# A change to a kernel

A Trainium2 kernel in raw Bass. Each change is traced through the code before it is run; then its result is given, and at the end why.

## The inputs

From the reference program:

~~~python
kernel_name = 'mk_flamingo_gated_d2_seqx_r8_045f1e'
~~~

The reference program's inputs, by name, type and shape:

~~~text
x: float32 [4, 256, 256]
ctx_1024: float32 [4, 1601, 128]
g_xattn: float32 [2]
g_ffn: float32 [2]
L0_xattn_Wq: float32 [256, 256]
L0_xattn_bq: float32 [256]
L0_xattn_Wk: float32 [128, 256]
L0_xattn_bk: float32 [256]
L0_xattn_Wv: float32 [128, 256]
L0_xattn_bv: float32 [256]
L0_xattn_Wkv_dca: float32 [128, 512]
L0_xattn_bkv_dca: float32 [512]
L0_xattn_qn_w: float32 [16]
L0_xattn_qn_b: float32 [16]
L0_xattn_kn_w: float32 [16]
L0_xattn_kn_b: float32 [16]
L0_xattn_kn_dca_w: float32 [16]
L0_xattn_kn_dca_b: float32 [16]
L0_xattn_Wo: float32 [256, 256]
L0_xattn_bo: float32 [256]
L0_ffn_gate_w: float32 [256, 32]
L0_ffn_w_gate: float32 [32, 256, 96]
L0_ffn_w_up: float32 [32, 256, 96]
L0_ffn_w_down: float32 [32, 96, 256]
L1_xattn_Wq: float32 [256, 2048]
L1_xattn_Wk: float32 [128, 2048]
L1_xattn_Wv: float32 [128, 2048]
L1_xattn_Wo: float32 [2048, 256]
L1_xattn_gq: float32 [128]
L1_xattn_gk: float32 [128]
L1_ffn_Wr: float32 [64, 256]
L1_ffn_router_bias: float32 [64]
L1_ffn_affinity: float32 [64, 4]
L1_ffn_te_W1: float32 [128, 256]
L1_ffn_te_b1: float32 [128]
L1_ffn_te_W2: float32 [4, 128]
L1_ffn_te_b2: float32 [4]
L1_ffn_Wg: float32 [64, 256, 64]
L1_ffn_Wu: float32 [64, 256, 64]
L1_ffn_Wd: float32 [64, 64, 256]
L1_ffn_Sg: float32 [2, 256, 256]
L1_ffn_Su: float32 [2, 256, 256]
L1_ffn_Sd: float32 [2, 256, 256]
~~~

## The kernel

This version passes the check below. Parts that the changes do not touch are left out, as marked.

~~~python
from contextlib import ExitStack
import numpy as np
import concourse.bass as bass
from concourse import mybir
F32 = mybir.dt.float32
F32R = mybir.dt.float32r
BF16 = mybir.dt.bfloat16
ALU = mybir.AluOpType
ACT = mybir.ActivationFunctionType
AX = mybir.AxisListType.X
P = 128
B, SQ, D = 4, 256, 256
KV, C = 1601, 128
NT = B * SQ // P
KD = D // P
# ... lines 16 to 23 stand in the diff
KMAIN = KV - DCA
KREST = KMAIN - P * (KT - 1)
DROW = P // 2
KC = P * (KT - 1)
HG = 4
NG = H0 // HG
SCALE0 = D0 ** -0.5
# ... lines 31 to 53 left out
def primed(count):
    return count + PRIME
class Steps:
    def __init__(self, eng, sem):
        self.eng, self.sem, self.n, self.i, self.per = eng, sem, 0, None, 0
    def did(self, ins):
        ins.then_inc(self.sem, 1)
        self.n += 1
    def wait(self):
        self.eng.wait_ge(self.sem, self.n if self.i is None else self.i * self.per + self.n)
    def do(self, ins):
        self.did(ins)
        self.wait()
# ... lines 67 to 101 left out
MISC = misc_numbers()
def program(nc, a, out, stages=4):
    ctx = ExitStack()
    with ctx:
        def sem(name):
            return ctx.enter_context(nc.semaphore(name))
        def sb(name, shape, dt=F32, scope=ctx):
            return scope.enter_context(nc.sbuf_tensor("s_" + name, shape, dt))
        ps = ctx.enter_context(nc.psum_tensor("ps", [P, 8, 512], F32))
        x = sb("x", [P, NT, D])
        xn = sb("xn", [P, NT, D])
        xnT = sb("xnT", [P, KD, NT * P])
        ident = sb("ident", [P, P])
        ones = sb("ones", [P, 8])
        tg = sb("tg", [P, 4])
# ... lines 117 to 120 left out
        gatew = sb("gatew", [P, KD, E0])
        unit_rows = sb("unit_rows", [2, P])
        xm = sb("xm", [P, KD, B])
        sa = ExitStack()
        wq0 = sb("wq0", [P, KD, D], scope=sa)
        wkv0 = sb("wkv0", [P, 2 * D], scope=sa)
        wdca0 = sb("wdca0", [P, 2 * D], scope=sa)
        wo0 = sb("wo0", [P, KD, D], scope=sa)
# ... lines 129 to 134 stand in the diff
        bsm = sb("bsm", [P, 32], scope=sa)
        ctxT0 = sb("ctxT0", [P, KC + 2 * P], scope=sa)
        qn = sb("qn", [P, NT, H0, D0], scope=sa)
        kx = sb("kx", [P, KT, H0, D0], scope=sa)
        vg = sb("vg", [P, 2, KT + 1, H0 * (D0 + 1) + D0 - 1], scope=sa)
        qd = sb("qd", [P, TB * H0 // 2, COPIES, 2 * D0], scope=sa)
        s1 = sb("s1", [P, KT * H0 + TB * H0], scope=sa)
        s2 = sb("s2", [P, KT * H0 + TB * H0], scope=sa)
        kf = sb("kf", [P, 2, HALF], scope=sa)
        kst = sb("kst", [P, 2, KT * P], F32R, scope=sa)
        kT0 = sb("kT0", [P, NG, 2, KT * P], F32R, scope=sa)
        qz = sb("qz", [P, 2, 2, 2 * SQ], F32R, scope=sa)
        p0 = sb("p0", [P, 4, HG * SQ], scope=sa)
# ... lines 148 to 217 left out
        qq1 = sb("qq1", [P, 2, H1 * SQ], F32R, scope=se)
        se.close()
        acc1 = xn
        WGU, WD, WGUS, WDS, XT = zip(experts0, experts1)
        w0s = nc.dram_tensor("w0s", (E0, NT * P), F32, kind="Internal").ap()
        w1s = nc.dram_tensor("w1s", (E1, NT * P), F32, kind="Internal").ap()
# ... lines 224 to 230 stand in the diff
            "kcol_loaded pad_zeroed vg_ones q0_made q0_read bound_sq bound_root bound0_ready "
            "wkv_loaded w0_centered w1_centered misc_made misc_read k_squared k_sq_read k_var k_std k_inverse k_scaled k_scaled_rest q_scaled qz_ready kst_ready "
            "kT_landed00 kT_landed01 kT_landed10 kT_landed11 kT_landed20 kT_landed21 kT_landed30 kT_landed31 wq_centered kf_made scores0 probs0 pv0 o0_read "
            "ctx_made cx_turned cxT_act y0_made x_updated gate_loaded rows_made share_made "
            "logits_made aff_made r_shifted r_exp sel_ready pos_made w_ready w_turned wT_ready "
            "xm_ready te_made te_gelu tl_made tl_shifted tl_exp td_ready td_turned tdT_ready "
# ... lines 237 to 246 left out
        def act_std(act, k, cols=slice(0, NT), half=0):
            act.wait_ge(s.ln_var, TURN_LN[k] + half + 1)
            nc.scalar.activation(lnr[:, cols], lnv[:, cols], ACT.Sqrt).then_inc(s.ln_std, 1)
        def act_take(act, k, half, chunks=(0,)):
            for c in chunks:
                act.wait_ge(s.ln_turned, 16 * k + 8 * half + 4 * (c + 1))
                nc.scalar.copy(xnT[:, c, half * HALF:(half + 1) * HALF], ps[:, turn_bank(k, half, c), :]).then_inc(s.xnT_act, 1)
# ... lines 254 to 263 stand in the diff
            nc.scalar.copy(XT[k // 2][:, 0, :, n], xnT[:, :, n]).then_inc(s.xT_hi, 1)
        def act_silu(act, u0, i, j, q0):
            act.wait_ge(s.g_made, at(u0, i, 4, j + 1))
            if q0 is None:
                act.wait_ge(s.h_made, primed(at(u0, i, 4, j)))
            else:
                act.wait_ge(s.h1_made, primed(at(q0, i, 4, j)))
                if i is None or j == 0:
                    act.wait_ge(s.h_made, primed(u0))
            nc.scalar.activation(sg[:], ps[:, 4, :], ACT.Silu).then_inc(s.silu_made, 1)
        def act_high(act, u0, i, j):
            act.wait_ge(s.h_made, primed(at(u0, i, 4, j + 1)))
            act.wait_ge(s.down_done, primed(at(u0 + (2 if u0 >= 2 * U0 else 1), i, 4, j - 1)))
            nc.scalar.copy(hs[:, j % 2, 0, :], hw[:, j % 2, :]).then_inc(s.hs_hi, 1)
# ... lines 278 to 281 left out
        def act_keep(act, f):
            act.wait_ge(s.down_done, primed(2 * U0 + 1 if f == 0 else 2 + 2 * U0 + 8 + E1))
            nc.scalar.copy(yT[:, 2:4, :], ps[:, 2:4, :]).then_inc(s.yT_act, 1)
# ... lines 285 to 288 left out
        def slot_free(eng, b, hp, t):
            old, back = (t - 4, 0) if 4 <= t < KT - 1 else (t + 8, 1) if t < 4 else (t, 1)
            eng.wait_ge(s.summed, primed(at((KT - 1) * 8 * b, hp, KT - 1, max(old, 1) - (KT - 1) * back)))
            if old in SPLIT1:
                eng.wait_ge(s.p_lo, primed(at(len(SPLIT1) * 8 * b, hp, len(SPLIT1), SPLIT1.index(old) + 1 - len(SPLIT1) * back)))
            else:
                eng.wait_ge(s.pv1, primed(at(KT * 8 * b, hp, KT, old + 1 - KT * back)))
        def pair_free(eng, b, hp, t):
            n = SPLIT1.index(t) - RING1
            old, back = (SPLIT1[n], 0) if n >= 0 else (SPLIT1[n + len(SPLIT1)], 1)
            eng.wait_ge(s.pv1, primed(at(KT * 8 * b, hp, KT, old + 1 - KT * back)))
# ... lines 300 to 340 left out
        def pe_down(pe, u0, i, j, loaded):
# ... lines 342 to 346 left out
            for k in range(KD):
# ... lines 348 to 351 left out
        def pe_turn_back(pe, f):
            for half in range(2):
                pe.wait_ge(s.yT_act if half else s.yT_kept, f + 1)
                for t in range(4):
                    for k in range(KD):
                        ins = nc.tensor.transpose(ps[:, 6 - 2 * half + t // 2, (t % 2) * D + k * P:(t % 2) * D + (k + 1) * P],
                                                  yT[:, 2 * half + k, t * P:(t + 1) * P], ident[:])
                ins.then_inc(s.y_turned, 1)
# ... lines 360 to 365 stand in the diff
                return p0[:, c, 0:n]
            return xnT[:, c % 2, 0:n]
        def landed(g, part):
            return ((s.kT_landed00, s.kT_landed01), (s.kT_landed10, s.kT_landed11),
                    (s.kT_landed20, s.kT_landed21), (s.kT_landed30, s.kT_landed31))[g][part]
        def group_of(ap, g):
            return ap[:, :, g * HG:(g + 1) * HG, :]
        block = ctx.enter_context(nc.Block())
# ... lines 374 to 381 left out
        def _(sp):
            for name in PRIMED:
                sp.sem_inc(S[name], PRIME)
            def load_ctx0(b):
                sp.dma_start(ctxT0[:, 0:KC], a["ctxT"][b][:, 0:KC]).then_inc(s.ctxT0_loaded, 16)
                sp.dma_start(ctxT0[:, KC:KC + KREST], a["ctxT"][b][:, KC:KMAIN]).then_inc(s.ctxT0_loaded, 16)
                sp.dma_start(ctxT0[:, KC + P + DROW:KC + P + DROW + DCA], a["ctxT"][b][:, KMAIN:KV]).then_inc(s.ctxT0_loaded, 16)
            sp.dma_start(wkv0[:], a["Wkv0"]).then_inc(s.wkv_loaded, 16)
            sp.dma_start(x[:], xf).then_inc(s.x_loaded, 16)
            sp.wait_ge(s.pad_zeroed, 1)
            load_ctx0(0)
            for dst, src in ((bkv0[:, 0, :], a["bkv0"][:, 0, :]), (wdca0[:], a["Wdca0"]),
                             (bkv0[0:DROW, 1, :], a["bkv0"][0:DROW, 0, :]), (bkv0[DROW:P, 1, :], a["bkv0"][DROW:P, 1, :]),
                             (wq0[:], a["L0_xattn_Wq"].rearrange("(k p) n -> p k n", p=P)), (bq0[:], a["bq0"])):
                sp.dma_start(dst, src).then_inc(s.w0_loaded, 16)
            for j, (name, row, first) in enumerate((("qnw", 0, 0), ("qnw", 1, 0), ("knwb", 0, 0), ("knwb", 1, 0))):
                sp.dma_start(wcol[:, j:j + 1], a[name][0, row, first:first + P].rearrange("(p o) -> p o", o=1)).then_inc(s.kcol_loaded, 16)
            for row in range(2):
                for k in range(2):
                    sp.dma_start(wcol[k * 64:k * 64 + 64, 4 + row:5 + row],
                                 a["knwb"][0, row, KT * HG * D0:KT * HG * D0 + 64].rearrange("(p o) -> p o", o=1)).then_inc(s.kcol_loaded, 16)
            for dst, src in ((bnd[:], a["bnd"]), (bo0[:], a["bo0"]),
                             (wo0[:], a["L0_xattn_Wo"].rearrange("(k p) n -> p k n", p=P))):
                sp.dma_start(dst, src).then_inc(s.small0_loaded, 16)
            sp.dma_start(tg[:], a["gates"]).then_inc(s.gates_loaded, 16)
            sp.dma_start(gatew[:], a["L0_ffn_gate_w"].rearrange("(k p) n -> p k n", p=P)).then_inc(s.gate_loaded, 16)
            def place_keys(b, half):
                for part, cols in enumerate((slice(0, 8 * P), slice(8 * P, KT * P))):
                    sp.wait_ge(s.kst_ready, 4 * b + 2 * half + part + 1)
                    for g in (2 * half, 2 * half + 1):
                        if b and part == 0:
                            sp.wait_ge(s.scores0, primed(STEPS0 * (b - 1) + KT * (g + 1)))
                        for i in range(2):
                            r = 64 * (g % 2) + 32 * i
                            for k in range(COPIES):
                                sp.dma_start(kT0[32 * k:32 * k + 32, g, i, cols].bitcast(F32),
                                             kst[r:r + 32, k % 2, cols].bitcast(F32)).then_inc(landed(g, part), 16)
            sp.wait_ge(s.misc_made, MISC["proj", 0, KT - 1] + 1)
            load_ctx0(1)
# ... lines 421 to 426 stand in the diff
            def unit0(i, m, split):
                slot, w = m % 2, s.wslot1 if m % 2 else s.wslot0
                if split is not None:
                    sp.wait_ge(s.wd_split, split)
                for de, c, n, r in PIECES0[m % 3]:
# ... lines 432 to 435 left out
            def shares0(i, m, free):
                slot, w = m % 2, s.bslot1 if m % 2 else s.bslot0
                if free is not None:
# ... lines 439 to 446 left out
            def load_router():
                for dst, src in ((wr1[:], a["WrT"].rearrange("(k p) n -> p k n", p=P)),
# ... lines 449 to 451 left out
                    sp.dma_start(dst, src).then_inc(s.router_loaded, 16)
            if stages < 2:
                return store(sp)
            sp.wait_ge(s.misc_made, MISC["keys", B - 1, 1, 3] + 1)
# ... lines 456 to 459 left out
            for dst, src in ((stage[:, 0:H1 * D1], a["L1_xattn_Wk"]), (wvT1, a["WvT1"]),
# ... lines 461 to 464 left out
                sp.dma_start(dst, src).then_inc(s.w1_loaded, 16)
# ... lines 466 to 493 left out
            def shared(j, slot, split):
                i, cols = j // 2, slice(j % 2 * P, (j % 2 + 1) * P)
# ... lines 496 to 498 left out
                for k, src in enumerate((a["L1_ffn_Sg"][i, :, cols], a["L1_ffn_Su"][i, :, cols])):
                    sp.dma_start(WGU[1][:, slot, k, :, :], src.rearrange("(k p) n -> p k n", p=P)).then_inc(w, 16)
                sp.dma_start(WD[1][:, slot, :], a["L1_ffn_Sd"][i, cols, :]).then_inc(w, 16)
# ... lines 502 to 527 left out
        def _(pool):
# ... lines 529 to 545 left out
            pool.sem_inc(s.vg_ones, 1)
            pool.wait_ge(s.q0_read, 4)
            for b in range(B):
# ... lines 549 to 551 left out
                if b:
                    pool.wait_ge(s.misc_made, MISC["query", b - 1, NG - 1] + 1)
                pairs = qn[:, TB * b:TB * b + TB].rearrange("p t (n h) d -> p (t n) (h d)", h=2)
                g_.tensor_copy(qd[:], pairs.unsqueeze(2).to_broadcast([P, TB * H0 // 2, COPIES, 2 * D0])).then_inc(s.q_scaled, 1)
                r = s1[:, 0:KT * H0].rearrange("p (t h) -> p t h", h=H0)
                for g in (2, 3):
                    g_.tensor_tensor(group_of(kx, g), group_of(kx, g),
                                     r[:, :, g * HG:(g + 1) * HG].unsqueeze(3).to_broadcast([P, KT, HG, D0]),
                                     ALU.mult).then_inc(s.k_scaled_rest, 1)
# ... lines 561 to 566 left out
            pool.wait_ge(s.misc_made, MISC["keys", B - 1, 1, 3] + 1)
# ... lines 568 to 572 left out
            def stream_rest(f, half):
                pool.wait_ge(s.xT_hi, 2 * f + half + 1)
                n = slice(half * HALF, (half + 1) * HALF)
                g_.tensor_tensor(XT[f][:, 1, :, n], xnT[:, :, n], XT[f][:, 0, :, n].bitcast(F32), ALU.subtract).then_inc(s.xT_lo, 1)
            def split_weights(f, slot, loaded, upped, downed):
# ... lines 578 to 583 left out
                g_.tensor_tensor(gus[1], gu, gus[0].bitcast(F32), ALU.subtract).then_inc(s.w_split, 1)
# ... lines 585 to 588 left out
                g_.tensor_tensor(ds[1], d, ds[0].bitcast(F32), ALU.subtract).then_inc(s.wd_split, 1)
# ... lines 590 to 605 left out
            g_.tensor_tensor(wk1[:, 1, :], stage[:, 0:H1 * D1], wk1[:, 0, :].bitcast(F32), ALU.subtract).then_inc(s.wk_lo, 1)
# ... lines 607 to 609 left out
            for tt in range(NT):
                if tt % TB == 0:
                    pool.wait_ge(s.ctx_kept, 2 * (tt // TB) + 1)
                    st = stage[:, KV:].rearrange("p (t c) -> p t c", c=C)
                    g_.tensor_tensor(ctx1[:, 1], st[:, 0:KT - 1, :], ctx1[:, 0].bitcast(F32), ALU.subtract).then_inc(s.ctx_low, 1)
                pool.wait_ge(s.q1_scale, tt + 1)
                for h in (slice(0, H1 // 2), slice(H1 // 2, H1)):
                    g_.tensor_tensor(q1[:, h, :], q1[:, h, :], rq1[:, 1, h].unsqueeze(2).to_broadcast([P, H1 // 2, D1]),
                                     ALU.mult).then_inc(s.q1_normed, 1)
                if tt == 0:
                    pool.wait_ge(s.m1_read, 4)
                    n = slice(0, H1 * D // 2)
                    g_.tensor_tensor(m1[:, 1, n], m1w[:], m1[:, 0, n].bitcast(F32), ALU.subtract).then_inc(s.m1_rest, 1)
# ... lines 623 to 627 left out
            for slot in range(2):
# ... lines 629 to 634 left out
                g_.tensor_tensor(gus[1], gu, gus[0].bitcast(F32), ALU.subtract).then_inc(s.w_split, 1)
            for slot in range(2):
                beside(slot + 5)
                d, ds = WD[1][:, slot, :], [WDS[1][:, slot, part, :] for part in range(2)]
                me.do(g_.tensor_tensor(ds[0], d, ones[:, 0:1].to_broadcast(list(d.shape)), ALU.mult))
                g_.tensor_tensor(ds[1], d, ds[0].bitcast(F32), ALU.subtract).then_inc(s.wd_split, 1)
            stream_rest(1, 1)
            for j in range(2):
                split_weights(1, j, base + 96, m0 + j + 1, m0 + j + 3)
            with pool.Fori(0, E1 // 4) as i:
                me.enter(i, 4)
                for slot in range(2):
                    split_weights(1, slot, i * 96 + (base + 96 + 96), i * 4 + (m0 + 2 * (2 * NSH + slot) - 4), i * 4 + (m0 + 2 * (2 * NSH + slot - 1)))
# ... lines 648 to 654 stand in the diff
                if b:
                    act.wait_ge(s.k_sq_read, primed(4 * b + c - 1))
                to = squares(b, c)
                if c < 3:
                    nc.scalar.activation(to, kx[:, 4 * c:4 * c + 4].rearrange("p t h d -> p (t h d)"), ACT.Square).then_inc(s.k_squared, 1)
                else:
                    act.wait_ge(s.q0_read, 4 if b else 1)
                    nc.scalar.activation(to[:, 0:D], kx[:, KT - 1].rearrange("p h d -> p (h d)"), ACT.Square).then_inc(s.act_steps, 1)
                    nc.scalar.activation(to[:, D:], qn[:, TB * b:TB * b + TB].rearrange("p t h d -> p (t h d)"),
                                         ACT.Square).then_inc(s.k_squared, 1)
            def key_std(b):
# ... lines 666 to 689 stand in the diff
                    act.wait_ge(s.scores0, primed(n + 1))
                    act.wait_ge(s.pv0, primed(n - 3))
                    col = 26 if step % KT == KT - 1 else 24
                    nc.scalar.activation(p0[:, n % 4, :], ps[:, 2 * (n % 3):2 * (n % 3) + 2, :].rearrange("p a n -> p (a n)"),
                                         ACT.Exp, bias=bsm[:, col:col + 1], scale=SCALE0).then_inc(s.probs0, 1)
                    if b < B - 1:
                        if step in SQUARE:
                            square(b + 1, SQUARE.index(step))
                        if step == ROOT:
# ... lines 699 to 705 stand in the diff
                nc.scalar.activation(re[:, tiles, 0:E0], rl[:, tiles, 0:E0], ACT.Exp).then_inc(s.r_exp, 1)
            act_std(act, 1, slice(0, 4), 0)
            act_take(act, 1, 0, (0, 1))
            act_std(act, 1, slice(4, 8), 1)
            act_split(act, 1, 0)
            shares_exp(0)
            act_take(act, 1, 1)
            act_split(act, 1, 1)
            shares_exp(1)
            def keep_gates(half):
                act.wait_ge(s.w_turned, half + 1)
                nc.scalar.copy(wtf[0:E0, half * HALF:(half + 1) * HALF], ps[0:E0, 7 - half, :]).then_inc(s.wT_ready, 1)
# ... lines 718 to 727 left out
            nc.scalar.copy(wk1[:, 0, :], stage[:, 0:H1 * D1]).then_inc(s.wk_hi, 1)
            act_keep(act, 0)
            nc.scalar.activation(rq1[0:1, 1, 0:1], ones[0:1, 0:1], ACT.Sqrt).then_inc(s.act_steps, 1)
            for j in range(8):
                n = slice(2 * D * j, 2 * D * (j + 1))
                act.wait_ge(s.m1_made, j + 1)
                nc.scalar.copy(m1[:, 0, n], ps[:, j % 4, :]).then_inc(s.m1_hi, 1)
                if j == 3:
                    act_std(act, 2)
                if j < 4:
                    nc.scalar.copy(m1w[:, n], ps[:, j % 4, :]).then_inc(s.m1_read, 1)
            for half in range(2):
                act_take(act, 2, half)
            for b in range(B):
                act.wait_ge(s.ctx1_loaded0, 16 * (b + 1))
                act.wait_ge(s.scores1, primed(KT * 8 * b))
                nc.scalar.copy(ctxT1[:, 0, 0:KV], stage[:, 0:KV]).then_inc(s.ctxT_hi, 1)
# ... lines 745 to 747 left out
                nc.scalar.copy(ctx1[:, 0], st[:, 0:KT - 1, :]).then_inc(s.ctx_kept, 1)
                nc.scalar.copy(ctxw[0:ROWS1[-1], 0, :], st[0:ROWS1[-1], KT - 1, :]).then_inc(s.ctx_kept, 1)
                def take_queries(tt, j):
# ... lines 751 to 756 left out
                    nc.scalar.copy(q1[:, 4 * j:4 * j + 4, :].rearrange("p h d -> p (h d)"), ps[:, bank, :]).then_inc(s.q1_read, 1)
                    nc.scalar.activation(q1T[:, 4 * j:4 * j + 4, :].rearrange("p h n -> p (h n)"), ps[:, bank, :],
                                         ACT.Square).then_inc(s.q1_read, 1)
                def split_products(tt, j):
                    act.wait_ge(s.qq_made, 4 * tt + j + 1)
                    nc.scalar.copy(qq_out(0, j, tt % TB), ps[:, 4 + j, :].rearrange("p (h n) -> p h n", h=4)).then_inc(s.qq_hi, 1)
# ... lines 763 to 785 left out
                nc.scalar.activation(rq1[0:1, 1, 0:1], ones[0:1, 0:1], ACT.Exp).then_inc(s.act_steps, 1)
# ... lines 787 to 790 left out
                def take_sums(hp):
                    act.wait_ge(s.pv1, primed(at(KT * 8 * b, hp, KT, 0)))
                    nc.scalar.copy(oT1[:, 0, :], ps[:, 4, :]).then_inc(s.o1_hi, 1)
                def exponentials(hp, first):
                    k = KT * 8 * b
                    for t in range(KT):
# ... lines 797 to 799 left out
                        for j in range(2):
                            ins = nc.scalar.activation(p1[0:r, SLOT1[t], j, :], ps[0:r, BANK1[t], j * SQ:(j + 1) * SQ], ACT.Exp,
                                                       bias=g1[0:r, 3:4], scale=rk_col(t, hp, j, r))
# ... lines 803 to 805 left out
                        if t in HI_ACT:
                            pair_free(act, b, hp, t)
                            act.wait_ge(s.probs1, primed(at(k, hp, KT, t + 1)))
                            nc.scalar.copy(ps1[:, SPLIT1.index(t) % RING1, 0, :], p1[:, SLOT1[t], :, :].rearrange("p a n -> p (a n)")).then_inc(s.p_hi, 1)
# ... lines 810 to 825 left out
            nc.scalar.activation(h1t[:], ps[:, 6, 0:B], ACT.Gelu, bias=teb1[:, 0:1], scale=1.0 / SQ).then_inc(s.te_gelu, 1)
# ... lines 827 to 831 left out
            nc.scalar.activation(re[:], re[:], ACT.Exp).then_inc(s.r_exp, 1)
            act_ffn(act, u0, None, range(3, 8), None)
            with act.Fori(0, E1 // 4) as i:
                act_ffn(act, u0 + 8, i, range(4), u0)
            act_keep(act, 1)
        @block.tensor
# ... lines 838 to 844 stand in the diff
                    pe.wait_ge(s.ctxT0_loaded, 48 * (b + 1))
                if b == 0 and t == KT - 1:
                    pe.wait_ge(s.w1_centered, 1)
                bank_free(m)
                to = ps[:, misc_bank(m), :]
                ins = nc.tensor.matmul(to, ctxT0[:, P * t:P * t + P], wkv0[:], start=True, stop=t < KT - 1)
                if t == KT - 1:
                    ins = nc.tensor.matmul(to, ctxT0[:, KC + P:KC + 2 * P], wdca0[:], start=False, stop=True)
                ins.then_inc(s.misc_made, 1)
            def project_queries(t):
                for k in range(KD):
                    ins = nc.tensor.matmul(ps[:, t // 2, (t % 2) * D:(t % 2 + 1) * D], xnT[:, k, t * P:(t + 1) * P],
                                           wq0[:, k, :], start=k == 0, stop=k == KD - 1)
                if t % 2:
                    ins.then_inc(s.q0_made, 1)
            def turn_queries(b, g):
# ... lines 861 to 867 left out
                ins.then_inc(s.misc_made, 1)
            def turn_keys(b, half, c):
# ... lines 870 to 876 left out
                ins.then_inc(s.misc_made, 1)
            def turn_ctx(c):
# ... lines 879 to 883 left out
                ins.then_inc(s.misc_made, 1)
            def turn_sums(b, g):
# ... lines 886 to 890 left out
                ins.then_inc(s.misc_made, 1)
# ... lines 892 to 954 left out
            pe.wait_ge(s.small0_loaded, 16 * 3)
            pe.wait_ge(s.misc_read, primed(MISC["ctx", 1] + 1))
# ... lines 957 to 964 left out
            pe.wait_ge(s.cxT_act, KD)
# ... lines 966 to 1045 left out
            for b in range(B):
# ... lines 1047 to 1071 left out
                for q, u, n in key_tiles(b):
# ... lines 1073 to 1091 left out
                    product(ps[0:ROWS1[u], n % 4, :], ctx_cols(u),
                            lambda part: wk1[:, part, q * 512:(q + 1) * 512]).then_inc(s.k1_made, 1)
# ... lines 1094 to 1100 left out
                def scores1(hp, t):
                    if t < KT - 1:
                        pe.wait_ge(s.probs1, primed(hp * KT + (k0 + (t - 2 if t >= 3 else t - 3))))
                    product(ps[0:ROWS1[t], BANK1[t], :], ctx_cols(t),
                            lambda part: qq1[:, part, bass.ds(hp * (2 * SQ), 2 * SQ)]).then_inc(s.scores1, 1)
# ... lines 1106 to 1226 left out
        def _(dve):
# ... lines 1228 to 1238 left out
            def variance(tiles):
                me.wait()
                cols = slice(tiles[0], tiles[-1] + 1)
                v.tensor_scalar(lnv[:, cols], mv[:, cols, 1], 1e-5, None, ALU.add).then_inc(s.ln_var, 1)
# ... lines 1243 to 1245 left out
            def apply_std(k, tiles, half):
                cols = slice(tiles[0], tiles[-1] + 1)
                dve.wait_ge(s.ln_std, TURN_LN[k] + half + 1)
                me.do(v.reciprocal(lnv[:, cols], lnr[:, cols]))
                for t in tiles:
                    v.tensor_scalar(xn[:, t, :], x[:, t, :], mv[:, t, 0:1], lnv[:, t:t + 1],
                                    ALU.subtract, ALU.mult).then_inc(s.ln_done, 1)
            def take_half(k, j):
                dve.wait_ge(s.ln_turned, 16 * k + 8 * (j + 1))
                v.tensor_copy(xnT[:, 1, j * HALF:(j + 1) * HALF], ps[:, turn_bank(k, j, 1), :]).then_inc(s.xnT_dve, 1)
            def take_turned(k):
                for j in range(2):
                    take_half(k, j)
            def bc(ap, n):
                return ap.unsqueeze(2).to_broadcast([ap.shape[0], ap.shape[1], n])
# ... lines 1261 to 1280 stand in the diff
                        (wq0[:].rearrange("p k (h d) -> p (k h) d", d=D0), KD * H0),
                        (bq0[:].rearrange("p (h d) -> p h d", d=D0), H0)]
            starts = np.cumsum([0] + [n for _, n in centered])
            def center(js, done):
# ... lines 1285 to 1294 stand in the diff
            dve.wait_ge(s.wkv_loaded, 16)
            center((0,), s.w0_centered)
            dve.wait_ge(s.x_loaded, 16)
            statistics(range(NT))
            normalize(0)
            dve.wait_ge(s.w0_loaded, 16 * 6)
            center((1, 2), s.w1_centered)
            def bounds():
                dve.wait_ge(s.bound_root, 1)
                pair = bsm[:, 12:18].rearrange("p (n two) -> p n two", two=2)
                root = bsm[:, 6:12].rearrange("p (n two) -> p n two", two=2)
                me.do(v.scalar_tensor_tensor(out=bsm[:, 18:21], in0=pair[:, :, 0], scalar=float(D0) ** 0.5, in1=root[:, :, 1],
                                             op0=ALU.mult, op1=ALU.add))
                me.do(v.tensor_scalar(bsm[:, 22:24], bsm[:, 19:21], bsm[:, 18:19], SCALE0, ALU.mult, ALU.mult))
                me.do(v.tensor_scalar(bsm[:, 22:24], bsm[:, 22:24], EXP_ROOM, 0.0, ALU.subtract, ALU.max))
                me.do(v.tensor_scalar(bsm[:, 24:26], bsm[:, 22:24], -1.0, None, ALU.mult))
                me.did(v.tensor_copy(bsm[0:DROW, 26:27], bsm[0:DROW, 24:25]))
                v.tensor_copy(bsm[DROW:P, 26:27], bsm[DROW:P, 25:26]).then_inc(s.bound0_ready, 1)
# ... lines 1313 to 1322 left out
            def bound_squares():
                dve.wait_ge(s.small0_loaded, 16 * 3)
                me.do(v.tensor_tensor(on0[:, 0:6, :], bnd[:], bnd[:], ALU.mult))
                v.tensor_reduce(bsm[:, 0:6], on0[:, 0:6, :], AX, ALU.add).then_inc(s.bound_sq, 1)
                me.do(v.tensor_reduce(bsm[:, 12:18], bnd[:], AX, ALU.max, apply_absolute_value=True))
            KQ = KT * H0
            def sum_squares(b, c):
                dve.wait_ge(s.k_squared, 4 * b + c + 1)
                to = s2[:, 4 * H0 * c:4 * H0 * (c + 1)] if c < 3 else s2[:, 12 * H0:]
                v.tensor_reduce(to, squares(b, c).rearrange("p (m d) -> p m d", d=D0), AX, ALU.add).then_inc(s.k_sq_read, 1)
            def key_variance(b):
                dve.wait_ge(s.k_sq_read, primed(4 * (b + 1)))
                v.tensor_scalar(s2[:], s2[:], 1.0 / D0, 1e-6, ALU.mult, ALU.add).then_inc(s.k_var, 1)
            def scale_keys(b, g):
                r = s1[:, 0:KQ].rearrange("p (t h) -> p t h", h=H0)[:, :, g * HG:(g + 1) * HG]
                v.tensor_tensor(group_of(kx, g), group_of(kx, g), r.unsqueeze(3).to_broadcast([P, KT, HG, D0]),
                                ALU.mult).then_inc(s.k_scaled, 1)
            def inverse_std(b):
# ... lines 1341 to 1344 left out
                v.reciprocal(s1[:], s2[:]).then_inc(s.k_inverse, 1)
                dve.wait_ge(s.k_inverse, b + 1)
            def take_queries(j):
                dve.wait_ge(s.q0_made, j + 1)
                v.tensor_tensor(qn[:, 2 * j:2 * j + 2, :, :].rearrange("p t h d -> p t (h d)"),
                                ps[:, j, :].rearrange("p (t n) -> p t n", t=2),
                                bq0[:].unsqueeze(1).to_broadcast([P, 2, D]), ALU.add).then_inc(s.q0_read, 1)
            def read_keys(b, half, c):
                m = MISC["keys", b, half, c]
                if c in (0, 2) and b + half:
                    for g in (2 - 2 * half, 3 - 2 * half):
                        dve.wait_ge(landed(g, c // 2), 32 * COPIES * (b + half))
                n, part = (HALF, 1) if c < 3 else (P, 2)
                if b + half:
                    dve.wait_ge(s.qz_ready, NG * b + (1 + (c == 3) if half else (c >= 2)))
                    dve.wait_ge(s.misc_made, m + 1)
                    f = kf[:, c % 2, 0:n]
                    for j in range(part):
                        cols = slice(j * n // part, (j + 1) * n // part)
                        ins = v.tensor_scalar(f[:, cols], ps[:, misc_bank(m), cols], wcol[:, 2 + 2 * j:3 + 2 * j], wcol[:, 3 + 2 * j:4 + 2 * j],
                                              ALU.mult, ALU.add)
                        if j < part - 1:
                            me.did(ins)
                    ins.then_inc(s.misc_read, 1)
                    dve.wait_ge(s.misc_read, primed(m + 1))
# ... lines 1370 to 1378 stand in the diff
                else:
                    me.did(ins)
            def read_queries(b, g):
                m = MISC["query", b, g]
# ... lines 1383 to 1389 stand in the diff
                src = ps[0:r, misc_bank(m), :].rearrange("p (i n) -> p i n", i=2)
                me.did(v.tensor_scalar(kf[0:r, :, 0:SQ], src, wcol[0:r, 6:7], wcol[0:r, 7:8], ALU.mult, ALU.add))
                v.tensor_scalar(kf[0:r, :, SQ:], src, wcol[0:r, 8:9], wcol[0:r, 9:10], ALU.mult, ALU.add).then_inc(s.misc_read, 1)
                dve.wait_ge(s.misc_read, primed(m + 1))
                q = qz[:, g % 2]
                me.do(v.tensor_copy(q[0:r], kf[0:r]))
                v.tensor_tensor(q[64:r], kf[64:r], q[64:r].bitcast(F32), ALU.subtract).then_inc(s.qz_ready, 1)
# ... lines 1397 to 1399 left out
            def read_sums(b, g):
                m = MISC["sums", b, g]
                dve.wait_ge(s.misc_made, m + 1)
                o = ps[:, MISCBANK, :].rearrange("p (n d) -> p n d", d=2 * D0)
                me.do(v.reciprocal(rd0[:], o[:, :, D0]))
                v.tensor_tensor(on0[:], o[:, :, 0:D0], bc(rd0[:], D0), ALU.mult).then_inc(s.misc_read, 1)
                dve.wait_ge(s.misc_read, primed(m + 1))
                v.tensor_tensor(xn[:, TB * b:TB * b + TB, g * HG * D0:(g + 1) * HG * D0].rearrange("p t (h d) -> p t h d", d=D0),
                                on0[:, 0:2 * HG, :].rearrange("p (t h) d -> p t h d", t=TB),
                                on0[:, 2 * HG:4 * HG, :].rearrange("p (t h) d -> p t h d", t=TB), ALU.add).then_inc(s.ctx_made, 1)
# ... lines 1410 to 1424 stand in the diff
                if t == 9:
                    columns()
                    bound_squares()
                if t == 11:
                    sum_squares(0, 1)
            take_queries(0)
            sum_squares(0, 2)
            sum_squares(0, 3)
            key_variance(0)
            for j in range(1, 4):
                take_queries(j)
# ... lines 1436 to 1445 stand in the diff
                if b:
                    read_sums(b - 1, 3)
                read_keys(b, 1, 1)
                read_keys(b, 1, 2)
                read_queries(b, 1)
                read_keys(b, 1, 3)
# ... lines 1452 to 1508 left out
            def ffn_product(u0, i, j, q0, first=None):
                n = slice((j % 2) * HALF, (j % 2 + 1) * HALF)
                dve.wait_ge(s.silu_made, at(u0, i, 4, j + 1))
                if q0 is not None:
# ... lines 1513 to 1517 left out
                    v.tensor_tensor(hh[:], sg[:], wB[:, j // 2, n], ALU.mult).then_inc(s.h1_made, 1)
# ... lines 1519 to 1521 left out
                v.tensor_tensor(hw[:, j % 2, :], sg[:] if q0 is None else hh[:], ps[:, 5, :], ALU.mult).then_inc(s.h_made, 1)
            def ffn_low(u0, i, j):
                dve.wait_ge(s.hs_hi, primed(at(u0, i, 4, j + 1)))
                v.tensor_tensor(hs[:, j % 2, 1, :], hw[:, j % 2, :], hs[:, j % 2, 0, :].bitcast(F32),
                                ALU.subtract).then_inc(s.hs_lo, 1)
# ... lines 1527 to 1534 left out
            def gates(half):
                tiles = slice(4 * half, 4 * half + 4)
# ... lines 1537 to 1540 left out
                v.tensor_tensor(rl[:, tiles, 0:E0], rr[:, tiles, 0:E0], bc(rsm[:, 0, tiles], E0), ALU.subtract).then_inc(s.r_shifted, 1)
            def select(half):
                tiles = range(4 * half, 4 * half + 4)
                cols = slice(tiles[0], tiles[-1] + 1)
# ... lines 1545 to 1562 left out
            def admit(half):
                cols = slice(4 * half, 4 * half + 4)
# ... lines 1565 to 1567 left out
                v.scalar_tensor_tensor(out=wf, in0=ps[:, 7 - half, 4 * half * E0:4 * (half + 1) * E0].rearrange("p (t e) -> p t e", t=4),
                                       scalar=float(CAP), in1=wf, op0=ALU.is_lt, op1=ALU.mult).then_inc(s.w_ready, 1)
            def first_unit(half):
                dve.wait_ge(s.share_made, half + 1)
                v.tensor_copy(wB[:, 0, half * HALF:(half + 1) * HALF], ps[:, 7 - half, :]).then_inc(s.bslot0, 16)
# ... lines 1573 to 1597 left out
            for j in range(4, 8):
                n = slice(2 * D * j, 2 * D * (j + 1))
                dve.wait_ge(s.m1_hi, j + 1)
                v.tensor_tensor(m1[:, 1, n], ps[:, j % 4, :], m1[:, 0, n].bitcast(F32), ALU.subtract).then_inc(s.m1_low, 1)
            for b in range(B):
# ... lines 1603 to 1610 left out
                v.tensor_tensor(ctxT1[:, 1, 0:KV], stage[:, 0:KV], ctxT1[:, 0, 0:KV].bitcast(F32), ALU.subtract).then_inc(s.ctxT_lo, 1)
                if b == 0:
# ... lines 1613 to 1618 left out
                    v.tensor_scalar(g1[:, 3:4], g1[:, 3:4], 0.0, -1.0, ALU.max, ALU.mult).then_inc(s.bound1_ready, 1)
                def low_products(tt, j):
# ... lines 1621 to 1623 left out
                    v.tensor_tensor(qq_out(1, j, tt % TB), ps[:, 4 + j, :].rearrange("p (h n) -> p h n", h=4),
                                    qq_out(0, j, tt % TB).bitcast(F32), ALU.subtract).then_inc(s.qq_read, 1)
                for q, u, n in key_tiles(b):
                    tt = TB * b + q // 2
                    if q % 2 == 0 and u == 0:
                        dve.wait_ge(s.q1_read, 8 * (tt + 1))
                        me.do(v.tensor_reduce(rq1[:, 1, :], q1T[:], AX, ALU.add))
                        v.tensor_scalar(rq1[:, 0, :], rq1[:, 1, :], 1.0 / D1, 1e-5, ALU.mult, ALU.add).then_inc(s.q1_var, 1)
                    dve.wait_ge(s.k1_squared, n + 1)
                    r = ROWS1[u]
                    v.tensor_reduce(rk1[0:r, u, 4 * q:4 * q + 4], ksq1[0:r, n % KSQ, :].rearrange("p (h d) -> p h d", h=4),
                                    AX, ALU.add).then_inc(s.k1_reduced, 1)
# ... lines 1636 to 1644 left out
                    if q % 2 == 0 and 9 <= u < 11:
                        for j in (2 * (u - 9), 2 * (u - 9) + 1):
                            dve.wait_ge(s.q1_turned, 4 * tt + j + 1)
                            v.tensor_scalar(q1T[:, 4 * j:4 * j + 4, :].rearrange("p h n -> p (h n)"), ps[:, 4 + j, :],
                                            g1[:, 2:3], None, ALU.mult).then_inc(s.q1T_ready, 1)
# ... lines 1650 to 1652 left out
                v.tensor_scalar(rk1[:], rk1[:], 1.0 / D1, 1e-5, ALU.mult, ALU.add).then_inc(s.k1_var, 1)
# ... lines 1654 to 1677 left out
                def low_sums(hp):
                    dve.wait_ge(s.o1_hi, at(8 * b, hp, 1, 0))
                    v.tensor_tensor(oT1[:, 1, :], ps[:, 4, :], oT1[:, 0, :].bitcast(F32), ALU.subtract).then_inc(s.o1_read, 1)
                def weights(hp, first):
# ... lines 1682 to 1684 left out
                    def split(t):
                        hi, lo = (ps1[:, SPLIT1.index(t) % RING1, part, :] for part in range(2))
                        if t in HI_DVE:
                            pair_free(dve, b, hp, t)
                            v.tensor_copy(hi, whole(t)).then_inc(s.p_hid, 1)
# ... lines 1690 to 1692 left out
                        v.tensor_tensor(lo, whole(t), hi.bitcast(F32), ALU.subtract).then_inc(s.p_lo, 1)
                    def add(t):
                        r = ROWS1[t]
                        if t == 1:
                            dve.wait_ge(s.den_made, primed(at(8 * b, hp, 1, 0)))
                            v.tensor_tensor(dsum[:], whole(0), whole(1), ALU.add).then_inc(s.summed, 1)
                        else:
                            dve.wait_ge(s.summed, primed(at(s0, hp, KT - 1, t - 1)))
                            v.tensor_tensor(dsum[0:r, :], dsum[0:r, :], whole(t)[0:r, :], ALU.add).then_inc(s.summed, 1)
# ... lines 1702 to 1719 left out
                if b == B - 1:
                    dve.wait_ge(s.xT_hi, 3)
                    n = slice(0, HALF)
                    v.tensor_tensor(XT[1][:, 1, :, n], xnT[:, :, n], XT[1][:, 0, :, n].bitcast(F32), ALU.subtract).then_inc(s.xT_lo, 1)
# ... lines 1724 to 1835 left out
~~~

## The check

Each version is built for the chip and then run in the instruction-level simulator with its race detector on. The run must end, and the outputs must be finite and agree with the reference within bounds. A version can fail by a data race, a semaphore race, a deadlock, NaN or inf, wrong values, a read of memory that it has not written, or a refusal by the build. The simulator fills memory that was never written with NaN and refuses most reads of bytes that still belong to an earlier tile.

## Change 1, to the kernel above

~~~diff
--- before.py
+++ after.py
@@ -16,8 +16,8 @@
 TB = SQ // P
 KT = -(-KV // P)
 HALF = 512
-TURN_ACT = (0, 2, 5, 7, 9)
-TURN_DVE = (0, 2, 3, 5, 7)
+TURN_ACT = (0, 4, 7, 9, 11)
+TURN_DVE = (0, 0, 1, 3, 5)
 TURN_LN = (0, 1, 3, 4)
 H0, D0 = 16, 16
 DCA = 16
@@ -129,6 +129,7 @@
         bq0 = sb("bq0", [P, D], scope=sa)
         bkv0 = sb("bkv0", [P, 2, 2 * D], scope=sa)
         bo0 = sb("bo0", [P, D], scope=sa)
+        vb0 = sb("vb0", [P, 2, KD], scope=sa)
         wcol = sb("wcol", [P, 12], scope=sa)
         msk = sb("msk", [P, 2, 4], scope=sa)
         bnd = sb("bnd", [P, 6, D0], scope=sa)
@@ -224,7 +225,7 @@
         wvT1 = wkv1[:, 0:H1 * C].rearrange("p (h c) -> p h c", h=H1)
         wo1 = wkv1[:, H1 * C:].rearrange("p (h n) -> p h n", h=H1)
         S = {n: sem(n) for n in (
-            "x_loaded gates_loaded w0_loaded small0_loaded ctxT0_loaded "
+            "vb_loaded v0_read x_loaded gates_loaded w0_loaded small0_loaded ctxT0_loaded "
             "router_loaded w1_loaded ctx1_loaded0 ctx1_loaded1 stored "
             "consts_made ident_made dve_steps act_steps pool_steps tanh_made "
             "ln_var ln_std ln_done ln_turned xnT_act xnT_dve "
@@ -254,10 +255,11 @@
         def act_turn(act, k):
             act_std(act, k)
             for half in range(2):
-                act_take(act, k, half)
+                act_take(act, k, half, (0, 1))
         def turned(eng, k, half):
-            eng.wait_ge(s.xnT_act, TURN_ACT[k] + (half + 2 if k == 1 else half + 1))
-            eng.wait_ge(s.xnT_dve, TURN_DVE[k] + (half if k == 1 else half + 1))
+            eng.wait_ge(s.xnT_act, TURN_ACT[k] + (2 * half + 2 if k == 0 else half + 2 if k == 1 else half + 1))
+            if k:
+                eng.wait_ge(s.xnT_dve, TURN_DVE[k] + (half if k == 1 else half + 1))
         def act_split(act, k, half):
             turned(act, k, half)
             n = slice(half * HALF, (half + 1) * HALF)
@@ -360,6 +362,10 @@
         MISCBANK, SUMBANK = 7, 6
         def misc_bank(m):
             return 4 + m % 4 if m <= MISC["query", 0, 0] else MISCBANK
+        def value_pieces(b, t):
+            pv = ps[:, misc_bank(MISC["proj", b, t]), :].rearrange("p (h two d) -> p h two d", two=2, d=D0)
+            return [(vg[r0:r0 + r, b % 2, tile, 0:H0 * (D0 + 1)].rearrange("p (h d) -> p h d", d=D0 + 1)[:, :, 0:D0], pv[r0:r0 + r, :, 1, :])
+                    for r0, r, tile in ([(0, P, t)] if t < KT - 1 else [(0, KREST, t), (DROW, DCA, KT)])]
         def squares(b, c):
             n = 4 * D if c < 3 else (KT - 12 + TB) * D
             if b == 0:
@@ -421,6 +427,12 @@
             for b in range(B):
                 place_keys(b, 0)
                 place_keys(b, 1)
+                if b == 0:
+                    for row in range(2):
+                        for c in range(KD):
+                            part = a["bkv0"][0, row, :].rearrange("(h two d) -> h two d", two=2, d=D0)[8 * c:8 * c + 8, 1, :]
+                            for h in range(8):
+                                sp.dma_start(vb0[D0 * h:D0 * h + D0, row, c:c + 1], part[h, :].rearrange("(p o) -> p o", o=1)).then_inc(s.vb_loaded, 16)
                 if 1 <= b + 1 < B - 1:
                     sp.wait_ge(s.misc_made, MISC["proj", b + 1, KT - 1] + 1)
                     load_ctx0(b + 2)
@@ -648,7 +660,19 @@
                 me.leave(E1 // 4)
         @block.scalar
         def _(act):
-            act_turn(act, 0)
+            def first_values(tiles):
+                for t in tiles:
+                    act.wait_ge(s.misc_made, MISC["proj", 0, t] + 1)
+                    for to, src in value_pieces(0, t):
+                        ins = nc.scalar.copy(to, src)
+                        if t == KT - 1 and to.shape[0] == KREST:
+                            ins.then_inc(s.act_steps, 1)
+                    ins.then_inc(s.v0_read, 1)
+            act_std(act, 0)
+            act.wait_ge(s.vg_ones, 1)
+            first_values(range(0, 4))
+            for half in range(2):
+                act_take(act, 0, half, (0, 1))
             def square(b, c):
                 last = 4 * c + 3 if c < 3 else KT - 1
                 act.wait_ge(s.misc_read, primed(MISC["proj", b, last] + 1))
@@ -666,24 +690,26 @@
                 act.wait_ge(s.k_var, b + 1)
                 nc.scalar.activation(s2[:], s2[:], ACT.Sqrt).then_inc(s.k_std, 1)
             for c in range(4):
+                if c:
+                    first_values(range(4 * c, min(4 * c + 4, KT)))
                 square(0, c)
             key_std(0)
             act.wait_ge(s.bound_sq, 1)
             nc.scalar.activation(bsm[:, 6:12], bsm[:, 0:6], ACT.Sqrt).then_inc(s.bound_root, 1)
-            act.wait_ge(s.vg_ones, 1)
             nc.scalar.activation(bsm[0:1, 30:31], ones[0:1, 0:1], ACT.Exp).then_inc(s.act_steps, 1)
+            act.wait_ge(s.gates_loaded, 16)
+            nc.scalar.activation(tg[:], tg[:], ACT.Tanh).then_inc(s.tanh_made, 1)
             for c in range(4):
                 m = MISC["keys", 0, 0, c]
                 act.wait_ge(s.misc_made, m + 1)
                 n, part = (HALF, 1) if c < 3 else (P, 2)
                 for j in range(part):
                     cols = slice(j * n // part, (j + 1) * n // part)
-                    ins = nc.scalar.activation(p0[:, c, cols], ps[:, misc_bank(m), cols], ACT.Identity,
-                                               bias=wcol[:, 3 + 2 * j:4 + 2 * j], scale=wcol[:, 2 + 2 * j:3 + 2 * j])
+                    for to in (p0[:, c, cols], kst[:, 0, c * HALF + cols.start:c * HALF + cols.stop]):
+                        ins = nc.scalar.activation(to, ps[:, misc_bank(m), cols], ACT.Identity,
+                                                   bias=wcol[:, 3 + 2 * j:4 + 2 * j], scale=wcol[:, 2 + 2 * j:3 + 2 * j])
                 ins.then_inc(s.kf_made, 1)
             act.wait_ge(s.bound0_ready, 1)
-            act.wait_ge(s.gates_loaded, 16)
-            nc.scalar.activation(tg[:], tg[:], ACT.Tanh).then_inc(s.tanh_made, 1)
             for b in range(B):
                 for step in range(STEPS0):
                     n = b * STEPS0 + step
@@ -699,7 +725,9 @@
                             key_std(b + 1)
             for c in range(KD):
                 act.wait_ge(s.cx_turned, 4 * (c + 1))
-                nc.scalar.copy(xnT[:, c, HALF:2 * HALF], ps[:, 4 + c, :]).then_inc(s.cxT_act, 1)
+                if c == 0:
+                    act.wait_ge(s.misc_read, primed(MISC["ctx", 0] + 1))
+                nc.scalar.activation(xnT[:, c, HALF:2 * HALF], ps[:, 4 + c, :], ACT.Identity, bias=vb0[:, 0, c:c + 1]).then_inc(s.cxT_act, 1)
             def shares_exp(half):
                 act.wait_ge(s.r_shifted, half + 1)
                 tiles = slice(4 * half, 4 * half + 4)
@@ -838,7 +866,14 @@
         def _(pe):
             pe.wait_ge(s.ident_made, 1)
             def bank_free(m):
-                pe.wait_ge(s.misc_read, primed(m - 3 if m <= MISC["query", 0, 0] else m))
+                if m == MISC["query", 0, 0]:
+                    pe.wait_ge(s.kf_made, 1)
+                elif m < MISC["query", 0, 0]:
+                    pe.wait_ge(s.misc_read, primed(m - 3))
+                else:
+                    pe.wait_ge(s.misc_read, primed(m))
+                if 3 < m <= KT + 3:
+                    pe.wait_ge(s.v0_read, m - 3)
             def project(b, t):
                 m = MISC["proj", b, t]
                 if t == 0:
@@ -1261,20 +1296,19 @@
             def read_projected(b, t):
                 m = MISC["proj", b, t]
                 if b == 0 and t == 0:
-                    dve.wait_ge(s.vg_ones, 1)
                     dve.wait_ge(s.w1_centered, 1)
                 dve.wait_ge(s.misc_made, m + 1)
                 pv = ps[:, misc_bank(m), :].rearrange("p (h two d) -> p h two d", two=2, d=D0)
                 bv = bkv0[:, t // (KT - 1), :].rearrange("p (h two d) -> p h two d", two=2, d=D0)
-                def value(r0, r, tile):
-                    to = vg[r0:r0 + r, b % 2, tile, 0:H0 * (D0 + 1)].rearrange("p (h d) -> p h d", d=D0 + 1)[:, :, 0:D0]
-                    return v.tensor_tensor(to, pv[r0:r0 + r, :, 1, :], bv[r0:r0 + r, :, 1, :], ALU.add)
-                me.did(v.tensor_tensor(kx[:, t], pv[:, :, 0, :], bv[:, :, 0, :], ALU.add))
-                if t < KT - 1:
-                    value(0, P, t).then_inc(s.misc_read, 1)
-                else:
-                    me.did(value(0, KREST, t))
-                    value(DROW, DCA, KT).then_inc(s.misc_read, 1)
+                ins = v.tensor_tensor(kx[:, t], pv[:, :, 0, :], bv[:, :, 0, :], ALU.add)
+                if b:
+                    me.did(ins)
+                    pieces = value_pieces(b, t)
+                    for to, src in pieces:
+                        ins = v.tensor_copy(to, src)
+                        if to is not pieces[-1][0]:
+                            me.did(ins)
+                ins.then_inc(s.misc_read, 1)
             centered = [(wkv0[:].rearrange("p (h two d) -> p h two d", two=2, d=D0)[:, :, 0, :], H0),
                         (wdca0[:].rearrange("p (h two d) -> p h two d", two=2, d=D0)[:, :, 0, :], H0),
                         (bkv0[:].rearrange("p n (h two d) -> p (n h) two d", two=2, d=D0)[:, :, 0, :], 2 * H0),
@@ -1285,10 +1319,9 @@
                 for j in js:
                     me.did(v.tensor_reduce(s1[:, starts[j]:starts[j + 1]], centered[j][0], AX, ALU.add))
                 me.wait()
-                cols = slice(starts[js[0]], starts[js[-1] + 1])
-                me.do(v.tensor_scalar(s1[:, cols], s1[:, cols], 1.0 / D0, None, ALU.mult))
                 for j in js:
-                    ins = v.tensor_tensor(centered[j][0], centered[j][0], bc(s1[:, starts[j]:starts[j + 1]], D0), ALU.subtract)
+                    ins = v.scalar_tensor_tensor(out=centered[j][0], in0=bc(s1[:, starts[j]:starts[j + 1]], D0), scalar=-1.0 / D0,
+                                                 in1=centered[j][0], op0=ALU.mult, op1=ALU.add)
                     if j < js[-1]:
                         me.did(ins)
                 ins.then_inc(done, 1)
@@ -1370,9 +1403,9 @@
                 else:
                     f = p0[:, c, 0:n]
                     dve.wait_ge(s.kf_made, c + 1)
-                    dve.sem_inc(s.misc_read, 1)
                 hi, lo = (kst[:, k, c * HALF:c * HALF + n] for k in range(2))
-                me.do(v.tensor_copy(hi, f))
+                if b + half:
+                    me.do(v.tensor_copy(hi, f))
                 ins = v.tensor_tensor(lo, f, hi.bitcast(F32), ALU.subtract)
                 if c % 2:
                     ins.then_inc(s.kst_ready, 1)
@@ -1383,7 +1416,8 @@
                 if NG * b + g > 1:
                     dve.wait_ge(s.scores0, primed(KT * (NG * b + g - 1)))
                 me.wait()
-                dve.wait_ge(s.kst_ready, 4 * b + (4 if g > 1 else 3 if g else 1 if b else 2))
+                if b + g:
+                    dve.wait_ge(s.kst_ready, 4 * b + (4 if g > 1 else 3 if g else 1 if b else 2))
                 dve.wait_ge(s.qz_ready, NG * b + g)
                 dve.wait_ge(s.misc_made, m + 1)
                 r = 32 * COPIES
@@ -1410,15 +1444,15 @@
             def take_ctx(c):
                 m = MISC["ctx", c]
                 dve.wait_ge(s.misc_made, m + 1)
-                v.tensor_copy(xnT[:, c, 0:HALF], ps[:, MISCBANK, :]).then_inc(s.misc_read, 1)
+                v.tensor_scalar(xnT[:, c, 0:HALF], ps[:, MISCBANK, :], vb0[:, 0, c:c + 1], None, ALU.add).then_inc(s.misc_read, 1)
             def add_bias():
                 dve.wait_ge(s.tanh_made, 1)
+                dve.wait_ge(s.vb_loaded, 16 * 32)
+                me.did(v.tensor_tensor(vb0[:, 0, :], vb0[:, 0, :], vb0[:, 1, :], ALU.add))
                 me.do(v.scalar_tensor_tensor(out=x[:], in0=bo0[:].unsqueeze(1).to_broadcast([P, NT, D]), scalar=tg[:, 0:1], in1=x[:],
                                              op0=ALU.mult, op1=ALU.add))
             for t in range(KT):
                 read_projected(0, t)
-                if t == 5:
-                    take_turned(0)
                 if t == 7:
                     center((3, 4), s.wq_centered)
                     sum_squares(0, 0)
@@ -1436,10 +1470,14 @@
             inverse_std(0)
             scale_keys(0, 0)
             scale_keys(0, 1)
-            for c in range(4):
-                read_keys(0, 0, c)
+            bounds()
+            read_keys(0, 0, 0)
+            read_keys(0, 0, 1)
+            dve.wait_ge(s.kf_made, 4)
+            dve.sem_inc(s.misc_read, 4)
             read_queries(0, 0)
-            bounds()
+            read_keys(0, 0, 2)
+            read_keys(0, 0, 3)
             for b in range(B):
                 more = b + 1 < B
                 read_keys(b, 1, 0)
~~~

### Trace

1. Hunks in order.
- TURN_ACT and TURN_DVE get new bases.
- vb0 [P,2,2] F32 is added (16 bytes per partition).
- Semaphores vb_loaded and v0_read are added.
- act_turn takes chunks (0,1); turned() changes for k=0.
- value_pieces() is added (vg targets, PSUM sources).
- SP adds 32 small DMAs into vb0.
- ACT gets first_values, an earlier Tanh, and writes to kst[:,0] beside p0.
- The ACT ctx copy gains a bias and a misc_read wait.
- bank_free changes.
- read_projected drops the V bias, and for b=0 the V write.
- center() fuses its multiply.
- read_keys(0,0,c) drops the hi copy and the sem_inc; read_queries(0,0) drops its kst_ready wait.
- take_ctx and add_bias use vb0; take_turned(0) goes.
- bounds() moves ahead of the first keys, and read_queries(0,0) moves between keys 1 and 2.

2. Turn counts. Turn 0 now makes 4 ACT and 0 DVE increments. Turn 1 makes 3 and 1, so the bases are 0,4,7,9 and 0,0,1,3. turned(0,half) asks for 2 then 4, matching take order (half 0 c0,c1; half 1 c0,c1). Would a hidden act_turn(act, 3) break this? Its call, if any, is in left-out lines; no printed line calls it.

3. Bias algebra. read_sums adds two separately normalised parts, main and DCA. Main rows used bias row 0 and DCA rows used row 1, so the missing term is row0+row1, which add_bias forms in vb0[:,0,:]. Feature 128c+16h+d lands at vb0[16h+d,row,c], from heads 8c..8c+7: 2*2*8 = 32 DMAs, and the wait is 16*32. All 128 partitions are written. take_ctx(c) and the ACT Identity both add column c per partition, which is the transposed layout. The order of add_bias before take_ctx is in left-out lines.

4. center(): in0 = sum broadcast, times -1/16, plus in1. This equals w - sum/16. Both inputs are in SBUF and start at partition 0.

5. PSUM banks for early misc tiles. With proj 0..12, keys 13..16 and query 17, m=4 waits v0_read 1 and misc_read primed(1), since both ACT and DVE read bank 4. m=16 waits v0_read 13 (proj 12, same bank). m=17 is bank 5, last held by m=13, read only by ACT; `pe.wait_ge(s.kf_made, 1)` covers it, and the increment sits on the second Identity. m=18 needs misc_read 18 = 13 + 4 (sem_inc) + 1 (query). The counts close.

6. Is `dve.sem_inc(s.misc_read, 4)` ordered with other increments? It follows kf_made >= 4, which needs key tile 16. That tile waited for primed(13), so all 13 projection increments had landed. Closed.

7. Can ACT stall PE? ACT reads proj 0..3, then takes turn 0, so projects 4..7 may run with v0_read 4. Project 8 needs v0_read 5, so the turn must be issued before it. The PE order is left out; nothing printed shows a cycle.

8. kst hi. ACT writes kst[:,0, c*512+...]: c=3 covers 1536..1664 as two 64-column parts, inside 1664. DVE waits kf_made c+1 before reading hi, then raises kst_ready, so the SP DMAs follow both writers. c=0's lo carries only me.did, and c=1's lo carries kst_ready on the same in-order engine. ScalarE and VectorE queues are strict FIFO by the Trainium skill's PSUM page. That page speaks of queue order, while the skill's VectorE page warns that a same-engine dependent read still needs a semaphore. Here the reader is a DMA, after the later instruction's completion; read_projected uses the same shape for kx and misc_read. No finding.

9. p0 has, among others, two lives: f = p0[:, c, 0:n] in read_keys(0,0,c), and the ring p0[:, n % 4, :] of the exponentials. What kept them apart before? ACT waited bound0_ready before its first Exp, and bounds() stood after read_keys(0,0,0..3) and read_queries(0,0). All the DVE reads of p0 were issued before the bound0_ready increment.

10. In the new order DVE does bounds(), keys 0, keys 1 (kst_ready 1), kf_made 4, sem_inc, read_queries(0,0) (qz_ready 1), keys 2, keys 3 (kst_ready 2). bound0_ready therefore precedes every DVE read of p0 in read_keys. ACT's remaining waits for Exp n are `s.scores0, primed(n + 1)` and `s.pv0, primed(n - 3)`.

11. Exp 0 and Exp 1 write p0[:,0] and p0[:,1]. scores0 needs kT0 columns 0:1024, placed after kst_ready 1, so the DVE reads of f for c=0,1 are done. Closed for n=0,1.

12. Exp 2 writes p0[:,2,0:1024]. DVE reads p0[:,2,0:512] in `v.tensor_tensor(lo, f, hi.bitcast(F32), ALU.subtract)` of read_keys(0,0,2). Scores for tiles 0..7 use part 0 only (`slice(0, 8 * P)`), issued after kst_ready 1. The query needs qz_ready 1, raised before keys 2. pv0 primed(-1) is trivial. No printed wait puts the keys 2 read before Exp 2. The same holds for Exp 3 against the read of p0[:,3,0:128] in keys 3: primed(0) is trivial.

13. Could PE close it indirectly? m=18 needs misc_read 18, reached inside read_queries, before keys 2. Only m=19 (misc_read 19, raised by read_keys(0,1,0) after keys 3) or a wait on landed part 1 would order it. Score tile 2 would have to stand behind one of these. The left-out PE lines decide. A three-slot score ring and key landings split by part point to early scores issued without either wait. In time DVE probably finishes first, since the DMA takes about 2 us, but duration is not an order.

14. Other places. read_queries(0,0) without kst_ready is safe: kf is not used by the half-0 keys of batch 0, and read_keys(0,1,c) waits qz_ready 1 before writing kf. Scores in banks 4 and 5 follow qz_ready 1, which now follows kf_made 4. vg slot 0 is written by ACT ahead of its Exps on the same queue. Earlier Tanh has gates_loaded before it.

15. Weighing. The arithmetic and bank counts close. The lost ordering is bound0_ready as the guard of p0[:,2] and p0[:,3]: an ACT write against a DVE read with nothing printed between them. Hidden risks (act_turn for turn 3, the add_bias position, the PE order) are weaker. The forecast is that the race detector reports p0 early in batch 0's attention, unless an unseen PE wait orders it.

Verdict before the run: it fails with a data race (chance of passing: 33 in 100).

### Result

The version failed with a data race.

~~~text
PsumBankConflict: PSUM bank conflict (core 0): DVE READ(ps) and the earlier Activation READ(ps) both use PSUM bank 4, partitions 0-31, and nothing orders them: the earlier instruction is Activation instruction #2 and engine DVE is only synchronized with Activation instructions through #1.
Prior Instruction I-1071 : ACT TensorCopy wait:S[misc_made]>=1 out=[dt.float32@s_vg_set:[[8036, 128], [17, 16], [1, 16]]] in=[dt.float32@ps_set+2064:[[4096, 128], [32, 16], [1, 16]]]  update:S[v0_read]++1
Current Instruction I-11137 : DVE TensorTensor wait:S[misc_made]>=1 out=[dt.float32@s_kx_set:[[3328, 128], [1, 256]]] in=[dt.float32@ps_set+2048:[[4096, 128], [32, 16], [1, 16]], dt.float32@s_bkv0_set:[[1024, 128], [32, 16], [1, 16]]] op=AluOpType.add  update:S[misc_read]++1
~~~

## Trying a fix

The message names two reads of PSUM bank 4: the ACT copy of projection tile 0 into `vg` and the DVE add into `kx`. Both wait only for `misc_made` 1, so the values in `first_values` and the keys in `read_projected(0, t)` may be read together. The change moved the values to ACT; DVE formerly read both. `v0_read` and `misc_read` hold back only PE. A repair must order the readers of every first-batch tile. ACT waiting for `misc_read` primed(t + 1) suits: `square` later asks for the same counts, and DVE need not wait for ACT at each tile. Steps 10 to 13 found another lost order: Exp 2 and 3 overwrite `p0` slots read by keys 2 and 3. A wait for `kst_ready` 2 before Exp 2 restores it.

~~~diff
--- before.py
+++ after.py
@@ -664,4 +664,5 @@
                 for t in tiles:
                     act.wait_ge(s.misc_made, MISC["proj", 0, t] + 1)
+                    act.wait_ge(s.misc_read, primed(MISC["proj", 0, t] + 1))
                     for to, src in value_pieces(0, t):
                         ins = nc.scalar.copy(to, src)
@@ -715,4 +716,6 @@
                     n = b * STEPS0 + step
                     act.wait_ge(s.scores0, primed(n + 1))
+                    if n == 2:
+                        act.wait_ge(s.kst_ready, 2)
                     act.wait_ge(s.pv0, primed(n - 3))
                     col = 26 if step % KT == KT - 1 else 24
~~~

Each ACT value read now follows the DVE read of its tile. DVE needs only ACT work that precedes the values of later tiles: `k_squared` 1 after tile 7, and 2 after tile 11. Keys 2 and 3 need no exponential, so `kst_ready` 2 arrives. The new risk is a cycle through the unprinted PE order, since ACT takes turn 0 after four DVE reads. The placement of `add_bias` and the reuse of `vb0` remain unseen. Passing is likelier than not. Chance of passing: 72 in 100.

The patched version passed the check.

The run confirms the ACT wait on `misc_read`; on a chip the patched version was not run. It cures the bank conflict, but makes turn 0's copies wait for four DVE reads and so for `w1_centered`. "hold back only PE" is false of `misc_read`: ACT waits for it in `square`. Whether left-out PE lines already ordered `p0` stays open; the `kst_ready` wait was not run alone and may be surplus.

## Why change 1 failed

The rule goes by bank and partition group: disjoint columns do not separate two engines, and two reads count as well, as the Trainium skill's PSUM page states. Before the change DVE alone read these tiles, `value(...)` included.

The possible second fault has its own rule: a slot may be overwritten only after its last reader. Before the change `bound0_ready` came after all the DVE reads of `p0`.

A chip is exposed too: the PSUM page measured ScalarE-read with VectorE-read on one bank and quadrant raising `PSUM_COLLISION`, mostly with wrong data. This kernel on a chip: not run.

The trace in hindsight. The outcome was reached by a wrong cause. Step 5 saw that "both ACT and DVE read bank 4", but used it only for PE's refill. Its counts hold; what it did not ask is whether the two readers are ordered against each other. Step 15's "The lost ordering is bound0_ready" is not the reported pair.

The `p0[:,2]` and `p0[:,3]` suspicion of steps 12 and 13 rested on left-out PE lines. The results do not settle it. The patched version closes it with `act.wait_ge(s.kst_ready, 2)` at `n == 2`, so it remains a possible second fault.

To carry over. When part of a PSUM tile's evacuation moves from one engine to another, check that the two readers of that bank, where they share a 32-partition group, are ordered against each other, not only that PE waits for both before refilling it.
